# A change to a kernel

A Trainium2 kernel in raw Bass. Each change is traced through the code before it is run; then its result is given, and at the end why.

## The inputs

The reference program's inputs, by name, type and shape:

~~~text
x: float32 [16, 64, 512]
ctx_1024: float32 [16, 1601, 512]
L0_xattn_Wq1: float32 [512, 512]
L0_xattn_Wk1: float32 [512, 512]
L0_xattn_Wv1: float32 [512, 512]
L0_xattn_Wq2: float32 [512, 512]
L0_xattn_Wk2: float32 [512, 512]
L0_xattn_Wv2: float32 [512, 512]
L0_xattn_fc1_w: float32 [512, 512]
L0_xattn_fc1_b: float32 [512]
L0_xattn_fc2_w: float32 [512, 512]
L0_xattn_fc2_b: float32 [512]
L0_xattn_ln1_g: float32 [512]
L0_xattn_ln1_b: float32 [512]
L0_xattn_ln2_g: float32 [512]
L0_xattn_ln2_b: float32 [512]
L0_xattn_ln3_g: float32 [512]
L0_xattn_ln3_b: float32 [512]
L0_attn_W_in: float32 [1536, 512]
L0_attn_conv_w: float32 [768, 4]
L0_attn_conv_b: float32 [768]
L0_attn_W_gates: float32 [1536, 768]
L0_attn_b_gates: float32 [1536]
L0_attn_forget_base: float32 [768]
L0_attn_W_out: float32 [512, 768]
L0_ffn_gate_w: float32 [8, 512]
L0_ffn_gate_proj_w: float32 [8, 1024, 512]
L0_ffn_up_proj_w: float32 [8, 1024, 512]
L0_ffn_down_proj_w: float32 [8, 512, 1024]
~~~

## The kernel

This version passes the check below. Parts that the changes do not touch are left out, as marked.

~~~python
from contextlib import ExitStack
import concourse.bass as bass
from concourse import mybir
from concourse.alu_op_type import AluOpType as ALU
ACT = mybir.ActivationFunctionType
AX_X = mybir.AxisListType.X
F32 = mybir.dt.float32
U32 = mybir.dt.uint32
I16 = mybir.dt.int16
P = 128
B, S, D = 16, 64, 512
T = B * S
NT = T // P
DC = D // P
SK = 1601
KT = SK // P
TAIL = SK - KT * P
KB = KT // 4
HID = 768
HC = HID // P
NE, TOPK, FF = 8, 2, 1024
FC = FF // P
CAP = int(1.25 * T / NE)
SLOTS = TOPK * CAP
NS = -(-SLOTS // P)
LAST = SLOTS - (NS - 1) * P
TRASH = NE * SLOTS
EPS = 1e-5
SCALE = float((D // 16) ** -0.5)
NEG = -1e38
CB = 3
ATANH_TERMS = 9
def dense_groups():
    g = [("m1", c) for c in range(DC)]
    g += [("t0", i) for i in range(NT)]
    g += [("gt", c, h) for h in range(2) for c in range(DC)]
    g += [("e", h) for h in range(2)]
    g += [("v", i) for i in range(NT)]
    g += [("len", h) for h in range(2)]
    g += [("m2", c) for c in range(DC)]
    g += [("pt", i) for i in range(NT)]
    g += [("z", i) for i in range(NT)]
    g += [("t1", i) for i in range(NT)]
    g += [("q", c, h) for h in range(2) for c in range(DC)]
    g += [("z2", i) for i in range(NT)]
    g += [("t2", i) for i in range(NT)]
    g += [("f1", c, h) for h in range(2) for c in range(DC)]
    g += [("f2", i) for i in range(NT)]
    g += [("t4", i) for i in range(NT)]
    g += [("xh", c, h) for c in range(HC) for h in range(2)]
    g += [("ga", c, h) for c in range(HC) for h in range(2)]
    g += [("fg", c, h) for c in range(HC) for h in range(2)]
    g += [("ig", c, h) for h in range(2) for c in range(HC)]
    g += [("wo", i) for i in range(NT)]
    g += [("t5", i) for i in range(NT)]
    g += [("lg",), ("rk",)]
    return g
def perceiver_program(nc, a, out):
    with ExitStack() as ctx:
        def sb(name, shape, dt=F32):
            return ctx.enter_context(nc.sbuf_tensor(name, shape, dt))
        def sem(name):
            return ctx.enter_context(nc.semaphore(name))
        ps = ctx.enter_context(nc.psum_tensor("ps", [P, 8, 512], F32))
# ... lines 65 to 67 left out
        def bank(*g):
            return ps[:, group_at[g][0], :]
        def wait_bank_free(pe, *g):
            k, use = group_at[g]
            if use:
                pe.wait_ge(evacuated[k], use)
        def wait_filled(eng, *g):
            eng.wait_ge(filled[group_at[g][0]], group_at[g][1] + 1)
        def wait_evacuated(eng, *g):
            eng.wait_ge(evacuated[group_at[g][0]], group_at[g][1] + 1)
        def signals_filled(ins, *g):
            ins.then_inc(filled[group_at[g][0]], 1)
        def signals_evacuated(ins, *g):
            ins.then_inc(evacuated[group_at[g][0]], 1)
        xr = sb("xr", [P, NT, D])
        hr = sb("hr", [P, NT, D])
        hT = sb("hT", [P, DC, T])
        ident = sb("ident", [P, P])
# ... lines 86 to 90 left out
        ones = sb("ones", [P, P])
# ... lines 92 to 121 left out
        s_cnt = sb("s_cnt", [S, CB, 8])
        BIG = 34920
        big = sb("big", [P, BIG])
        def at(off, *shape):
            n = 1
            for x in shape:
                n *= x
            assert off + n <= BIG, (off, shape)
            v = big[:, off:off + n]
            if len(shape) == 2:
                v = v.rearrange("p (a b) -> p a b", b=shape[1])
            return v
        wq1T, wk1T, m1 = at(6656, DC, D), at(8704, DC, D), at(10752, DC, D)
        wq2T, wk2T, gT = at(12800, DC, D), at(14848, DC, D), at(16896, DC, T)
        wv1, sP, m2, vv = at(20992, DC, D), at(23040, NT, P), at(24064, DC, D), at(26112, NT, D)
        ne, pad, sT = at(6656, NT, P), at(7680, NT, P), at(16896, NT, P)
        zeros = at(33316, D)
        CW = (KT + 1) * D
        cbuf = [at(j * CW, KT + 1, D) for j in range(CB)]
        cT = [hT[:, :, 0:512], hT[:, :, 512:1024]]
        qT = at(19968, DC, T)
        es = [at(24064 + j * SK, SK) for j in range(CB)]
        pts = at(28867, KT + 1, S)
        qs = [at(29699 + j * 256, DC, S) for j in range(CB)]
        kidx, wv2, kpad = at(30467, 801).bitcast(I16), at(31268, DC, D), at(33316, SK)
        fc1, fc2, f1T = at(6656, DC, D), at(8704, DC, D), at(24064, DC, T)
        wga, win, alp = at(0, HC, 2 * HID), at(13312, DC, 2 * HID), at(13312, HC, T)
        xhc, gel = at(19456, HC, T), at(25600, HC, T)
        bet = [at(9216 + c * T, T) if c < 4 else at(31744 + (c - 4) * T, T) for c in range(HC)]
        wout = hT[:].rearrange("p c t -> p (c t)")[:, 0:HC * D].rearrange("p (c d) -> p c d", d=D)
# ... lines 152 to 154 left out
        EW = 2 * DC * FF + FC * D
        wg = [at(j * EW, DC, FF) for j in range(2)]
        wu = [at(j * EW + DC * FF, DC, FF) for j in range(2)]
        wd = [at(j * EW + 2 * DC * FF, FC, D) for j in range(2)]
        hid = [at(2 * EW + j * FC * SLOTS, FC, SLOTS) for j in range(2)]
        ye = [at(29696 + j * NS * D, NS, D) for j in range(2)]
        yg = [at(32768 + j * 2 * D, TOPK, D) for j in range(2)]
        xe = [hflat[:, j * NS * D:(j + 1) * NS * D].rearrange("p (s d) -> p s d", d=D) for j in range(2)]
        htf = hT[:].rearrange("p c t -> p (c t)")
        xeT = [htf[:, j * DC * SLOTS:(j + 1) * DC * SLOTS].rearrange("p (c s) -> p c s", s=SLOTS)
               for j in range(2)]
        sg = [htf[:, 2560 + j * SLOTS:2560 + (j + 1) * SLOTS] for j in range(2)]
        xs = nc.dram_tensor("xs", (TRASH + TOPK * T, D), F32, kind="Internal").ap()
        ys = nc.dram_tensor("ys", (TRASH, D), F32, kind="Internal").ap()
        x_in = [sem(f"x_in{j}") for j in range(4)]
        consts_in, lnw_in, wq1_in, wq2_in, wv1_in = map(sem, ("consts_in", "lnw_in", "wq1_in", "wq2_in", "wv1_in"))
        wv2_in, fc_in, win_in, wga_in, wout_in = map(sem, ("wv2_in", "fc_in", "win_in", "wga_in", "wout_in"))
# ... lines 172 to 176 left out
        ctx_in = [sem(f"ctx_in{j}") for j in range(CB)]
        q_ready, tp_done, tp_act, tp_dve, e_done, e_evac = map(
            sem, ("q_ready", "tp_done", "tp_act", "tp_dve", "e_done", "e_evac"))
        cnt_ne, cnt_done, len_done, sm_step, exp_done = map(sem, ("cnt_ne", "cnt_done", "len_done", "sm_step", "exp_done"))
        pt_done, pt_evac, o_done, o_evac = map(sem, ("pt_done", "pt_evac", "o_done", "o_evac"))
# ... lines 182 to 194 left out
        LAC_STEPS = 2 + 3 + 2 + 2 * (ATANH_TERMS - 2) + 4
        block = ctx.enter_context(nc.Block())
        @block.sync
        def _(sp):
            def load(dst, src, signal):
                sp.dma_start(dst, src).then_inc(signal, 16)
            def weights(dst, src, signal):
                load(dst, src.rearrange("(c p) n -> p c n", p=P), signal)
# ... lines 203 to 219 left out
            def load_context(n, j):
                rows = a["ctx"][bass.ds(n, 1), :, :].rearrange("o k d -> (o k) d")
                load(cbuf[j][:, 0:KT, :], rows[0:KT * P, :].rearrange("(p k) d -> p k d", k=KT), ctx_in[j])
                load(cbuf[j][0:TAIL, KT, :], rows[KT * P:SK, :], ctx_in[j])
            load_context(0, 0)
            for h in range(2):
                for c in range(DC):
                    wait_evacuated(sp, "q", c, h)
            load_context(1, 1)
            load_context(2, 2)
            with sp.Fori(0, 4) as i:
                for j in range(CB):
                    sp.wait_ge(o_done, i * CB + (j + 1))
                    load_context(i * CB + (CB + j), j)
            sp.wait_ge(o_done, 13)
            load_context(15, 0)
            sp.wait_ge(o_done, 14)
            weights(fc1, a["fc1_w"], fc_in)
            weights(fc2, a["fc2_w"], fc_in)
            sp.wait_ge(o_done, 15)
            weights(win, a["w_inT"], win_in)
            for i in range(NT):
                wait_filled(sp, "f2", i)
            weights(wga, a["w_gatesT"], wga_in)
            for c in range(HC):
                for h in range(2):
                    wait_filled(sp, "ga", c, h)
            weights(wout, a["w_outT"], wout_in)
            def load_expert(n, j):
                one = a["w_gate"][bass.ds(n, 1), :, :].rearrange("o d f -> (o d) f")
                weights(wg[j], one, wgu_in[j])
                one = a["w_up"][bass.ds(n, 1), :, :].rearrange("o d f -> (o d) f")
                weights(wu[j], one, wgu_in[j])
            def load_down(n, j):
                one = a["w_down"][bass.ds(n, 1), :, :].rearrange("o f d -> (o f) d")
                weights(wd[j], one, wd_in[j])
            def load_rows(n, j):
                rows = xs[bass.ds(n * SLOTS, SLOTS), :]
                load(xe[j][:, 0:NS - 1, :], rows[0:(NS - 1) * P, :].rearrange("(s p) d -> p s d", p=P), xe_in[j])
                load(xe[j][0:LAST, NS - 1, :], rows[(NS - 1) * P:SLOTS, :], xe_in[j])
            for c in range(HC):
                for h in range(2):
                    wait_filled(sp, "ig", c, h)
            load_expert(0, 0)
            sp.wait_ge(gated, 2 * HC)
            load_down(0, 0)
            load_expert(1, 1)
            load_down(1, 1)
            sp.wait_ge(scattered, 16 * NT * TOPK)
            load_rows(0, 0)
            load_rows(1, 1)
# ... lines 271 to 284 left out
        def _(pe):
            def product(g, cols, pairs):
                wait_bank_free(pe, *g)
                for k, (lhsT, rhs) in enumerate(pairs):
                    mm = nc.tensor.matmul(bank(*g)[:, 0:cols], lhsT, rhs, start=(k == 0), stop=(k == len(pairs) - 1))
                signals_filled(mm, *g)
            def transpose_rows(g, rows):
                wait_bank_free(pe, *g)
                for c in range(DC):
                    mm = nc.tensor.transpose(bank(*g)[:, c * P:(c + 1) * P], rows[:, c * P:(c + 1) * P], ident[:])
                signals_filled(mm, *g)
            def tok(i):
                return slice(i * P, (i + 1) * P)
            def half(h):
                return slice(h * 512, (h + 1) * 512)
# ... lines 300 to 352 left out
            def transpose_block(n, j, kb, first=False):
                if kb == 0:
                    pe.wait_ge(ctx_in[j], n["ctx"])
                if kb == KB:
                    pe.wait_ge(tp_act, n["n"] * 6 + 5)
                    for d in range(DC):
                        mm = nc.tensor.transpose(ps[:, 0, d * TAIL:(d + 1) * TAIL],
                                                 cbuf[j][0:TAIL, KT, d * P:(d + 1) * P], ident[0:TAIL, 0:TAIL])
                    mm.then_inc(tp_done, 1)
                    return
                for d in range(DC):
                    if d < 2 and not (first and kb == 0):
                        pe.wait_ge(tp_act, n["n"] * 6 + (2 * kb - 1 + d))
                        if d == 0 and kb == 0:
                            pe.wait_ge(tp_dve, n["n"] * 7)
                    if d >= 2 and not (first and kb == 0):
                        pe.wait_ge(tp_dve, n["n"] * 7 + (2 * kb - 1 + d - 2 - (1 if kb == 0 else 0)))
                    for t in range(4):
                        mm = nc.tensor.transpose(ps[:, d, t * P:(t + 1) * P],
                                                 cbuf[j][:, 4 * kb + t, d * P:(d + 1) * P], ident[:])
                    mm.then_inc(tp_done, 1)
            def scores(n, j, kb, first=False):
                if kb == 0:
                    pe.wait_ge(q_ready, n["n"] + 1)
                if kb == KB:
                    pe.wait_ge(tp_dve, n["n"] * 7 + 7)
                else:
                    pe.wait_ge(tp_act, n["n"] * 6 + (2 * kb + 2))
                    pe.wait_ge(tp_dve, n["n"] * 7 + (2 * kb + 2))
                if not (first and kb < 2):
                    pe.wait_ge(e_evac, n["n"] * 4 + (kb - 1))
                w = TAIL if kb == KB else 512
                for d in range(DC):
                    mm = nc.tensor.matmul(ps[0:S, 4 + kb % 2, 0:w], qs[j][:, d, :], cT[kb % 2][:, d, 0:w],
                                          start=(d == 0), stop=(d == DC - 1))
                mm.then_inc(e_done, 1)
            def spread_length(n, j, first=False):
                pe.wait_ge(cnt_done, n["n"] + 1)
                if not first:
                    pe.wait_ge(o_evac, n["n"])
                nc.tensor.matmul(ps[0:S, 7, 256:257], ones[0:1, 0:S], s_cnt[0:1, j, 0:1],
                                 start=True, stop=True).then_inc(len_done, 1)
            def values(b, j):
                pe.wait_ge(sm_step, b["n"] * 9 + 9)
                for t in range(KT + 1):
                    if t == 8:
                        mm.then_inc(pt_done, 1)
                        pe.wait_ge(pt_evac, b["n"] * 3 + 1)
                    m = P if t < KT else TAIL
                    dst, src = ps[0:m, 6, (t % 8) * S:(t % 8 + 1) * S], es[j][0:S, t * P:t * P + m]
                    if t % 8 == 0:
                        mm = nc.tensor.matmul(dst, src, ident[0:S, 0:S], start=True, stop=True)
                    else:
                        mm = nc.tensor.transpose(dst, src, ident[0:S, 0:S])
                mm.then_inc(pt_done, 1)
                pe.wait_ge(pt_evac, b["n"] * 3 + 3)
                for d in range(DC):
                    for t in range(KT + 1):
                        m = P if t < KT else TAIL
                        mm = nc.tensor.matmul(ps[:, 7, d * S:(d + 1) * S], cbuf[j][0:m, t, d * P:(d + 1) * P],
                                              pts[0:m, t, :], start=(t == 0), stop=(t == KT))
                mm.then_inc(o_done, 1)
            def step(n, b, jn, jb, first=False, last=False):
                if not last:
                    transpose_block(n, jn, 0, first)
                    for kb in range(1, KB + 1):
                        transpose_block(n, jn, kb, first)
                        scores(n, jn, kb - 1, first)
                    scores(n, jn, KB, first)
                if not first:
                    values(b, jb)
                if not last:
                    spread_length(n, jn, first)
            def count(n, ctx):
                return {"n": n, "ctx": ctx}
            step(count(0, 32), None, 0, None, first=True)
            with pe.Fori(0, (B - 1) // CB) as i:
                for j in range(CB):
                    jn = (j + 1) % CB
                    step(count(i * CB + (j + 1), i * 32 + (64 if jn == 0 else 32)), count(i * CB + j, None), jn, j)
            step(None, count(B - 1, None), None, 0, last=True)
            pe.wait_ge(wv2_in, 16)
            pe.wait_ge(o_evac, B)
            for i in range(NT):
                product(("z2", i), 512, [(qT[:, d, tok(i)], wv2[:, d, :]) for d in range(DC)])
# ... lines 438 to 485 left out
            W = TOPK * NE
# ... lines 487 to 492 left out
            def slots(s):
                return P if s < NS - 1 else LAST
# ... lines 495 to 531 left out
            def nth(n, half):
                return {"n": n, "half": half}
# ... lines 534 to 542 left out
        def _(act):
            def copy_out(dst, src_bank, g):
                wait_filled(act, *g)
                signals_evacuated(nc.scalar.copy(dst, src_bank), *g)
            def transposed_out(name, i):
                copy_out(hT[:, :, i * P:(i + 1) * P], bank(name, i).rearrange("p (c t) -> p c t", t=P), (name, i))
# ... lines 549 to 572 left out
            def block_out(n, kb, first=False):
                if not (first and kb < 2):
                    act.wait_ge(e_done, n * 4 + (kb - 1))
                for d in range(2):
                    act.wait_ge(tp_done, n * 13 + (4 * kb + d + 1))
                    nc.scalar.copy(cT[kb % 2][:, d, :], ps[:, d, :]).then_inc(tp_act, 1)
            def scores_out(n, j, kb):
                act.wait_ge(e_done, n * 4 + (kb + 1))
                w = TAIL if kb == KB else 512
                nc.scalar.copy(es[j][0:S, kb * 512:kb * 512 + w], ps[0:S, 4 + kb % 2, 0:w]).then_inc(e_evac, 1)
            def probabilities(b, j):
                act.wait_ge(sm_step, b * 9 + 6)
                nc.scalar.activation(es[j][0:S, :], es[j][0:S, :], ACT.Exp, bias=s_cnt[:, j, 5:6], scale=SCALE,
                                     accum_out=s_cnt[:, j, 6:7]).then_inc(exp_done, 1)
            def step(n, b, jn, jb, first=False, last=False):
                if not last:
                    block_out(n, 0, first)
                    block_out(n, 1, first)
                    scores_out(n, jn, 0)
                if not first:
                    probabilities(b, jb)
                if not last:
                    block_out(n, 2)
                    for kb in range(1, KB + 1):
                        scores_out(n, jn, kb)
            step(0, None, 0, None, first=True)
            with act.Fori(0, (B - 1) // CB) as i:
                for j in range(CB):
                    step(i * CB + (j + 1), i * CB + j, (j + 1) % CB, j)
            step(None, B - 1, None, 0, last=True)
            for i in range(NT):
                transposed_out("t2", i)
            for h in range(2):
                for c in range(DC):
                    wait_filled(act, "f1", c, h)
                    signals_evacuated(nc.scalar.activation(f1T[:, c, h * 512:(h + 1) * 512], bank("f1", c, h),
                                                           ACT.Relu, bias=fc1b[:, c:c + 1]), "f1", c, h)
# ... lines 610 to 648 left out
            def silus(n, first=False):
                for f in range(FC):
                    act.wait_ge(gu_done, n * (2 * FC) + (2 * f + 1))
                    if not (first and f < 2):
                        act.wait_ge(hid_done, n * FC + (f - 1))
                    nc.scalar.activation(sg[f % 2], ps[:, f % 2, 0:SLOTS], ACT.Silu).then_inc(silu_done, 1)
            def slots_out(n, j, s):
                m = P if s < NS - 1 else LAST
                act.wait_ge(xt_done, n * NS + (s + 1))
                nc.scalar.copy(xeT[j][:, :, s * P:s * P + m],
                               ps[:, 7, 0:DC * m].rearrange("p (c m) -> p c m", m=m)).then_inc(xt_evac, 1)
# ... lines 660 to 675 left out
        def _(dve):
            V = nc.vector
            def norm_stats(L, i, src):
                n = L * NT + i + 1
                V.bn_stats(stats[:, i, :], src).then_inc(ln_stats, 1)
                dve.wait_ge(ln_stats, n)
                V.bn_aggr(mv[:, i, :], stats[:, i, :]).then_inc(ln_mv, 1)
            def norm_apply(L, i, src):
                dve.wait_ge(ln_rstd, L * NT + i + 1)
                V.tensor_scalar(hr[:, i, :], src, mv[:, i, 0:1], rstd[:, i:i + 1],
                                ALU.subtract, ALU.mult).then_inc(ln_norm, 1)
            def bc(col):
                return col.unsqueeze(2).to_broadcast([P, 4, P])
            def mask4(m):
                return m[:].unsqueeze(1).to_broadcast([P, 4, P])
# ... lines 691 to 699 left out
            def chained(ins):
                steps[0] += 1
                ins.then_inc(sa_step, 1)
                dve.wait_ge(sa_step, steps[0])
# ... lines 704 to 729 left out
            def residual(name, i, into):
                wait_filled(dve, name, i)
                ins = V.tensor_tensor(into, into, bank(name, i), ALU.add)
                signals_evacuated(ins, name, i)
                wait_evacuated(dve, name, i)
# ... lines 735 to 741 left out
            def block_out(n, kb, first=False):
                if not (first and kb < 2):
                    dve.wait_ge(e_done, n * 4 + (kb - 1))
                if kb == KB:
                    dve.wait_ge(tp_done, n * 13 + 13)
                    V.tensor_copy(cT[kb % 2][:, :, 0:TAIL],
                                  ps[:, 0, 0:DC * TAIL].rearrange("p (c t) -> p c t", t=TAIL)).then_inc(tp_dve, 1)
                    return
                for d in range(2, DC):
                    dve.wait_ge(tp_done, n * 13 + (4 * kb + d + 1))
                    V.tensor_copy(cT[kb % 2][:, d, :], ps[:, d, :]).then_inc(tp_dve, 1)
            def count_keys(n, j):
                dve.wait_ge(e_evac, n * 4 + 4)
                V.tensor_scalar(kpad[0:1, :], es[j][0:1, :], 0.0, None, ALU.not_equal,
                                ALU.add, accum_out=s_cnt[0:1, j, 0:1]).then_inc(cnt_done, 1)
            def shift(b, j):
                c = s_cnt
                dve.wait_ge(len_done, b + 1)
                V.tensor_copy(c[:, j, 1:2], ps[0:S, 7, 256:257]).then_inc(sm_step, 1)
                dve.wait_ge(sm_step, b * 9 + 1)
                V.reciprocal(c[:, j, 2:3], c[:, j, 1:2]).then_inc(sm_step, 1)
                V.tensor_scalar(kpad[0:S, :], kidx[0:S, 0:SK], c[:, j, 1:2], NEG, ALU.is_ge, ALU.mult).then_inc(sm_step, 1)
                dve.wait_ge(sm_step, b * 9 + 3)
                V.tensor_tensor(c[:, j, 3:4], c[:, j, 1:2], c[:, j, 2:3], ALU.mult).then_inc(sm_step, 1)
            def shift_max(b, j):
                c = s_cnt
                V.tensor_tensor_reduce(es[j][0:S, :], es[j][0:S, :], kpad[0:S, :], 1.0, -3e38, ALU.add, ALU.max,
                                       c[:, j, 4:5]).then_inc(sm_step, 1)
                dve.wait_ge(sm_step, b * 9 + 5)
                V.tensor_scalar(c[:, j, 5:6], c[:, j, 4:5], -SCALE, None, ALU.mult).then_inc(sm_step, 1)
            def normalise(b, j):
                c = s_cnt
                dve.wait_ge(exp_done, b + 1)
                V.reciprocal(c[:, j, 7:8], c[:, j, 6:7]).then_inc(sm_step, 1)
                dve.wait_ge(sm_step, b * 9 + 7)
                V.tensor_tensor(c[:, j, 7:8], c[:, j, 7:8], c[:, j, 3:4], ALU.mult).then_inc(sm_step, 1)
                dve.wait_ge(sm_step, b * 9 + 8)
                V.tensor_scalar(es[j][0:S, :], es[j][0:S, :], c[:, j, 7:8], None, ALU.mult).then_inc(sm_step, 1)
            def values_out(b, j):
                dve.wait_ge(pt_done, b * 2 + 1)
                V.tensor_copy(pts[:, 0:8, :], ps[:, 6, :].rearrange("p (t q) -> p t q", q=S)).then_inc(pt_evac, 1)
                dve.wait_ge(pt_done, b * 2 + 2)
                V.tensor_copy(pts[:, 8:KT, :], ps[:, 6, 0:(KT - 8) * S].rearrange("p (t q) -> p t q", q=S))\
                    .then_inc(pt_evac, 1)
                V.tensor_copy(pts[0:TAIL, KT, :], ps[0:TAIL, 6, (KT - 8) * S:(KT - 7) * S]).then_inc(pt_evac, 1)
                dve.wait_ge(o_done, b + 1)
                V.tensor_copy(qT[:, :, bass.ds(b * S, S)],
                              ps[:, 7, 0:DC * S].rearrange("p (c q) -> p c q", q=S)).then_inc(o_evac, 1)
            def step(n, b, jn, jb, first=False, last=False):
                if not last:
                    block_out(n, 0, first)
                if not first:
                    shift(b, jb)
                if not last:
                    block_out(n, 1, first)
                if not first:
                    shift_max(b, jb)
                if not last:
                    block_out(n, 2)
                    block_out(n, KB)
                if not first:
                    normalise(b, jb)
                    values_out(b, jb)
                if not last:
                    count_keys(n, jn)
            step(0, None, 0, None, first=True)
            with dve.Fori(0, (B - 1) // CB) as i:
                for j in range(CB):
                    step(i * CB + (j + 1), i * CB + j, (j + 1) % CB, j)
            step(None, B - 1, None, 0, last=True)
# ... lines 812 to 819 left out
            def lac_chained(ins):
                lsteps[0] += 1
                ins.then_inc(lac_step, 1)
                dve.wait_ge(lac_step, lsteps[0])
# ... lines 824 to 899 left out
            def rt_chained(ins):
                rsteps[0] += 1
                ins.then_inc(rt_step, 1)
                dve.wait_ge(rt_step, rsteps[0])
            def over_e(col, n=NT):
                return col.unsqueeze(2).to_broadcast([P, n, NE])
# ... lines 906 to 966 left out
        def _(pool):
            G = nc.gpsimd
# ... lines 969 to 975 left out
            def norm_scale(L, i):
                n = L * NT + i + 1
                pool.wait_ge(ln_mv, n)
                G.tensor_scalar(veps[:, i:i + 1], mv[:, i, 1:2], EPS, None, ALU.add).then_inc(ln_veps, 1)
                pool.wait_ge(ln_veps, n)
                G.tensor_tensor(rstd[:, i:i + 1], veps[:, i:i + 1], consts[:, 0:1], ALU.pow).then_inc(ln_rstd, 1)
# ... lines 982 to 987 left out
            def norms(L, gained):
                for i in range(NT):
                    norm_scale(L, i)
                    if gained and i:
                        gain_and_bias(L, i - 1)
                if gained:
                    gain_and_bias(L, NT - 1)
# ... lines 995 to 997 left out
            for h in range(2):
                for c in range(DC):
                    wait_evacuated(pool, "q", c, h)
            def queries(n, j):
                G.tensor_copy(qs[j], qT[:, :, bass.ds(n * S, S)]).then_inc(q_ready, 1)
            for j in range(CB):
                queries(j, j)
            with pool.Fori(0, (B - 1) // CB - 1) as i:
                for j in range(CB):
                    pool.wait_ge(e_done, i * (4 * CB) + (4 * j + 4))
                    queries(i * CB + (CB + j), j)
            pool.wait_ge(e_done, 4 * (B - CB))
            queries(B - 1, 0)
# ... lines 1011 to 1039 left out
_OUT = "out"
def kernel(**inputs):
# ... lines 1042 to 1046 left out
    def cols(w, n):
        return np.ascontiguousarray(w.reshape(n, P).T)
    rows, keys = np.arange(P)[:, None], np.arange(P)[None, :]
# ... lines 1050 to 1052 left out
    kidx = np.concatenate([(np.arange(P)[None, :] * KT + np.arange(KT)[:, None]).reshape(-1), np.arange(KT * P, SK)])
# ... lines 1054 to 1076 left out
    a = {k: nc.dram_tensor("in_" + k, x.shape, mybir.dt.from_np(x.dtype), kind="ExternalInput").ap() for k, x in arrays.items()}
    out = nc.dram_tensor(_OUT, (T, D), F32, kind="ExternalOutput").ap()
# ... lines 1079 to 1082 left out
~~~

## The check

Each version is built for the chip and then run in the instruction-level simulator with its race detector on. The run must end, and the outputs must be finite and agree with the reference within bounds. A version can fail by a data race, a semaphore race, a deadlock, NaN or inf, wrong values, a read of memory that it has not written, or a refusal by the build. The simulator fills memory that was never written with NaN and refuses most reads of bytes that still belong to an earlier tile.

## Change 1, to the kernel above

~~~diff
--- before.py
+++ after.py
@@ -6,6 +6,7 @@
 AX_X = mybir.AxisListType.X
 F32 = mybir.dt.float32
 U32 = mybir.dt.uint32
+F32R = mybir.dt.float32r
 I16 = mybir.dt.int16
 P = 128
 B, S, D = 16, 64, 512
@@ -28,7 +29,7 @@
 EPS = 1e-5
 SCALE = float((D // 16) ** -0.5)
 NEG = -1e38
-CB = 3
+CB = 2
 ATANH_TERMS = 9
 def dense_groups():
     g = [("m1", c) for c in range(DC)]
@@ -79,9 +80,11 @@
             ins.then_inc(filled[group_at[g][0]], 1)
         def signals_evacuated(ins, *g):
             ins.then_inc(evacuated[group_at[g][0]], 1)
+        BIG = 39272
+        base = -(-nc.sbuf_base // 32) * 32
+        big = sb("big", [P, BIG])
         xr = sb("xr", [P, NT, D])
         hr = sb("hr", [P, NT, D])
-        hT = sb("hT", [P, DC, T])
         ident = sb("ident", [P, P])
         own = sb("own", [P, P])
         cmask = sb("cmask", [P, P])
@@ -120,8 +123,6 @@
         scat = sb("scat", [P, NT * TOPK], U32)
         gath = sb("gath", [P, NT * TOPK], U32)
         s_cnt = sb("s_cnt", [S, CB, 8])
-        BIG = 34920
-        big = sb("big", [P, BIG])
         def at(off, *shape):
             n = 1
             for x in shape:
@@ -131,39 +132,47 @@
             if len(shape) == 2:
                 v = v.rearrange("p (a b) -> p a b", b=shape[1])
             return v
+        def rounded(name, off, *shape):
+            n = 1
+            for x in shape:
+                n *= x
+            assert off + n <= BIG, (off, shape)
+            return nc.alloc_sbuf_tensor_at(name, [P, *shape], F32R, offset=base + 4 * off)
+        HT = 34920
+        hT = at(HT, DC, T)
         wq1T, wk1T, m1 = at(6656, DC, D), at(8704, DC, D), at(10752, DC, D)
-        wq2T, wk2T, gT = at(12800, DC, D), at(14848, DC, D), at(16896, DC, T)
-        wv1, sP, m2, vv = at(20992, DC, D), at(23040, NT, P), at(24064, DC, D), at(26112, NT, D)
-        ne, pad, sT = at(6656, NT, P), at(7680, NT, P), at(16896, NT, P)
-        zeros = at(33316, D)
+        wq2T, wk2T, gT = at(12800, DC, D), at(14848, DC, D), at(27712, DC, T)
+        wv1, sP, m2, vv = at(31808, DC, D), at(33856, NT, P), at(21504, DC, D), at(17408, NT, D)
+        ne, pad, sT = at(6656, NT, P), at(7680, NT, P), at(8704, NT, P)
+        zeros = at(24300, D)
         CW = (KT + 1) * D
         cbuf = [at(j * CW, KT + 1, D) for j in range(CB)]
-        cT = [hT[:, :, 0:512], hT[:, :, 512:1024]]
-        qT = at(19968, DC, T)
-        es = [at(24064 + j * SK, SK) for j in range(CB)]
-        pts = at(28867, KT + 1, S)
-        qs = [at(29699 + j * 256, DC, S) for j in range(CB)]
-        kidx, wv2, kpad = at(30467, 801).bitcast(I16), at(31268, DC, D), at(33316, SK)
-        fc1, fc2, f1T = at(6656, DC, D), at(8704, DC, D), at(24064, DC, T)
-        wga, win, alp = at(0, HC, 2 * HID), at(13312, DC, 2 * HID), at(13312, HC, T)
-        xhc, gel = at(19456, HC, T), at(25600, HC, T)
-        bet = [at(9216 + c * T, T) if c < 4 else at(31744 + (c - 4) * T, T) for c in range(HC)]
-        wout = hT[:].rearrange("p c t -> p (c t)")[:, 0:HC * D].rearrange("p (c d) -> p c d", d=D)
+        qT = at(13312, DC, T)
+        es = [at(17408 + j * (SK + 1), SK) for j in range(CB)]
+        pts = at(20612, KT + 1, S)
+        qs = [rounded(f"qs{j}", 21448 + j * DC * P, DC, P) for j in range(CB)]
+        qf = at(39016, DC, S)
+        osb = at(22472, D)
+        kpad, kidx, wv2 = at(23240, SK), at(24848, 801).bitcast(I16), at(25656, DC, D)
+        cT = [[rounded(f"cT{j}{part}", (HT, 27712)[j] + part * DC * 512, DC, 512) for part in range(2)]
+              for j in range(2)]
+        fc1, fc2, f1T = at(0, DC, D), at(2048, DC, D), at(17408, DC, T)
+        wout, wga, win, alp = at(0, HC, D), at(4096, HC, 2 * HID), at(27712, DC, 2 * HID), at(27712, HC, T)
+        xhc, gel = at(13312, HC, T), at(19456, HC, T)
+        bet = [at(o, T) for o in (25600, 26624, 33856, HT, HT + 1024, HT + 2048)]
         hflat = hr[:].rearrange("p i d -> p (i d)")
         raw = [hflat[:, j * T:(j + 1) * T] for j in range(2)]
         sgi = [hflat[:, 2 * T + j * 512:2 * T + (j + 1) * 512] for j in range(2)]
         EW = 2 * DC * FF + FC * D
-        wg = [at(j * EW, DC, FF) for j in range(2)]
-        wu = [at(j * EW + DC * FF, DC, FF) for j in range(2)]
-        wd = [at(j * EW + 2 * DC * FF, FC, D) for j in range(2)]
-        hid = [at(2 * EW + j * FC * SLOTS, FC, SLOTS) for j in range(2)]
-        ye = [at(29696 + j * NS * D, NS, D) for j in range(2)]
+        wg = [at(3072 + j * EW, DC, FF) for j in range(2)]
+        wu = [at(3072 + j * EW + DC * FF, DC, FF) for j in range(2)]
+        wd = [at(3072 + j * EW + 2 * DC * FF, FC, D) for j in range(2)]
+        hid = [at(27648 + j * FC * SLOTS, FC, SLOTS) for j in range(2)]
+        ye = [at(j * NS * D, NS, D) for j in range(2)]
         yg = [at(32768 + j * 2 * D, TOPK, D) for j in range(2)]
         xe = [hflat[:, j * NS * D:(j + 1) * NS * D].rearrange("p (s d) -> p s d", d=D) for j in range(2)]
-        htf = hT[:].rearrange("p c t -> p (c t)")
-        xeT = [htf[:, j * DC * SLOTS:(j + 1) * DC * SLOTS].rearrange("p (c s) -> p c s", s=SLOTS)
-               for j in range(2)]
-        sg = [htf[:, 2560 + j * SLOTS:2560 + (j + 1) * SLOTS] for j in range(2)]
+        xeT = [at(HT + j * DC * SLOTS, DC, SLOTS) for j in range(2)]
+        sg = [at(HT + 2560 + j * SLOTS, SLOTS) for j in range(2)]
         xs = nc.dram_tensor("xs", (TRASH + TOPK * T, D), F32, kind="Internal").ap()
         ys = nc.dram_tensor("ys", (TRASH, D), F32, kind="Internal").ap()
         x_in = [sem(f"x_in{j}") for j in range(4)]
@@ -174,11 +183,12 @@
             sem, ("ln_stats", "ln_mv", "ln_veps", "ln_rstd", "ln_norm", "ln_gain", "ln_out"))
         res_sum, res_half = sem("res_sum"), sem("res_half")
         sa_step, sa_cnt, sa_shift, sa_exp, sa_prob = map(sem, ("sa_step", "sa_cnt", "sa_shift", "sa_exp", "sa_prob"))
-        ctx_in = [sem(f"ctx_in{j}") for j in range(CB)]
-        q_ready, tp_done, tp_act, tp_dve, e_done, e_evac = map(
-            sem, ("q_ready", "tp_done", "tp_act", "tp_dve", "e_done", "e_evac"))
+        ctx_in = [[sem(f"ctx_in{j}_{kb}") for kb in range(KB + 1)] for j in range(CB)]
+        q_high, q_ready, tp_done, tp_high, tp_low, e_done, e_high, e_evac = map(
+            sem, ("q_high", "q_ready", "tp_done", "tp_high", "tp_low", "e_done", "e_high", "e_evac"))
         cnt_ne, cnt_done, len_done, sm_step, exp_done = map(sem, ("cnt_ne", "cnt_done", "len_done", "sm_step", "exp_done"))
-        pt_done, pt_evac, o_done, o_evac = map(sem, ("pt_done", "pt_evac", "o_done", "o_evac"))
+        pt_done, pt_evac, pv_done, o_copied, o_done, o_evac = map(
+            sem, ("pt_done", "pt_evac", "pv_done", "o_copied", "o_done", "o_evac"))
         conv_step, conv_done, lac_step, lac_done = map(sem, ("conv_step", "conv_done", "lac_step", "lac_done"))
         alpha_done, square_done, alpha_reset, beta_done = map(sem, ("alpha_done", "square_done", "alpha_reset", "beta_done"))
         rec_step, gated = sem("rec_step"), sem("gated")
@@ -217,33 +227,34 @@
             weights(wk2T, a["wk2T"], wq2_in)
             load(lnw[:], a["lnw"].partition_broadcast(P), lnw_in)
             weights(wv2, a["wv2"], wv2_in)
-            def load_context(n, j):
+            def load_context(n, j, kb):
                 rows = a["ctx"][bass.ds(n, 1), :, :].rearrange("o k d -> (o k) d")
-                load(cbuf[j][:, 0:KT, :], rows[0:KT * P, :].rearrange("(p k) d -> p k d", k=KT), ctx_in[j])
-                load(cbuf[j][0:TAIL, KT, :], rows[KT * P:SK, :], ctx_in[j])
-            load_context(0, 0)
+                if kb == KB:
+                    load(cbuf[j][0:TAIL, KT, :], rows[KT * P:SK, :], ctx_in[j][kb])
+                else:
+                    load(cbuf[j][:, 4 * kb:4 * kb + 4, :],
+                         rows[0:KT * P, :].rearrange("(p k) d -> p k d", k=KT)[:, 4 * kb:4 * kb + 4, :], ctx_in[j][kb])
+            for kb in range(KB + 1):
+                load_context(0, 0, kb)
             for h in range(2):
                 for c in range(DC):
                     wait_evacuated(sp, "q", c, h)
-            load_context(1, 1)
-            load_context(2, 2)
-            with sp.Fori(0, 4) as i:
+            for kb in range(KB + 1):
+                load_context(1, 1, kb)
+            with sp.Fori(0, B // CB - 1) as i:
                 for j in range(CB):
-                    sp.wait_ge(o_done, i * CB + (j + 1))
-                    load_context(i * CB + (CB + j), j)
-            sp.wait_ge(o_done, 13)
-            load_context(15, 0)
-            sp.wait_ge(o_done, 14)
+                    for kb in range(KB + 1):
+                        sp.wait_ge(pv_done, i * (CB * (KB + 1)) + (j * (KB + 1) + kb + 1))
+                        load_context(i * CB + (CB + j), j, kb)
+            sp.wait_ge(pv_done, (B - 1) * (KB + 1))
             weights(fc1, a["fc1_w"], fc_in)
             weights(fc2, a["fc2_w"], fc_in)
-            sp.wait_ge(o_done, 15)
+            sp.wait_ge(e_done, B * (KB + 1))
             weights(win, a["w_inT"], win_in)
+            sp.wait_ge(pv_done, B * (KB + 1))
+            weights(wga, a["w_gatesT"], wga_in)
             for i in range(NT):
                 wait_filled(sp, "f2", i)
-            weights(wga, a["w_gatesT"], wga_in)
-            for c in range(HC):
-                for h in range(2):
-                    wait_filled(sp, "ga", c, h)
             weights(wout, a["w_outT"], wout_in)
             def load_expert(n, j):
                 one = a["w_gate"][bass.ds(n, 1), :, :].rearrange("o d f -> (o d) f")
@@ -263,6 +274,8 @@
             load_expert(0, 0)
             sp.wait_ge(gated, 2 * HC)
             load_down(0, 0)
+            for i in range(NT):
+                wait_filled(sp, "wo", i)
             load_expert(1, 1)
             load_down(1, 1)
             sp.wait_ge(scattered, 16 * NT * TOPK)
@@ -350,54 +363,46 @@
             for h in range(2):
                 for c in range(DC):
                     wait_evacuated(pe, "q", c, h)
-            def transpose_block(n, j, kb, first=False):
-                if kb == 0:
-                    pe.wait_ge(ctx_in[j], n["ctx"])
+            def transpose_block(n, landed, j, kb, first=False):
+                pe.wait_ge(ctx_in[j][kb], landed)
                 if kb == KB:
-                    pe.wait_ge(tp_act, n["n"] * 6 + 5)
+                    pe.wait_ge(tp_low, n * 13 + 9)
                     for d in range(DC):
                         mm = nc.tensor.transpose(ps[:, 0, d * TAIL:(d + 1) * TAIL],
                                                  cbuf[j][0:TAIL, KT, d * P:(d + 1) * P], ident[0:TAIL, 0:TAIL])
                     mm.then_inc(tp_done, 1)
                     return
                 for d in range(DC):
-                    if d < 2 and not (first and kb == 0):
-                        pe.wait_ge(tp_act, n["n"] * 6 + (2 * kb - 1 + d))
-                        if d == 0 and kb == 0:
-                            pe.wait_ge(tp_dve, n["n"] * 7)
-                    if d >= 2 and not (first and kb == 0):
-                        pe.wait_ge(tp_dve, n["n"] * 7 + (2 * kb - 1 + d - 2 - (1 if kb == 0 else 0)))
+                    if kb:
+                        pe.wait_ge(tp_low, n * 13 + (4 * kb - 3 + d))
+                    elif d == 0 and not first:
+                        pe.wait_ge(tp_low, n * 13)
                     for t in range(4):
                         mm = nc.tensor.transpose(ps[:, d, t * P:(t + 1) * P],
                                                  cbuf[j][:, 4 * kb + t, d * P:(d + 1) * P], ident[:])
                     mm.then_inc(tp_done, 1)
             def scores(n, j, kb, first=False):
                 if kb == 0:
-                    pe.wait_ge(q_ready, n["n"] + 1)
-                if kb == KB:
-                    pe.wait_ge(tp_dve, n["n"] * 7 + 7)
-                else:
-                    pe.wait_ge(tp_act, n["n"] * 6 + (2 * kb + 2))
-                    pe.wait_ge(tp_dve, n["n"] * 7 + (2 * kb + 2))
+                    pe.wait_ge(q_ready, n + 1)
+                pe.wait_ge(tp_low, n * 13 + min(4 * kb + 4, 13))
                 if not (first and kb < 2):
-                    pe.wait_ge(e_evac, n["n"] * 4 + (kb - 1))
-                w = TAIL if kb == KB else 512
+                    pe.wait_ge(e_evac, n * 4 + (kb - 1))
+                w = TAIL + 1 if kb == KB else 512
                 for d in range(DC):
-                    mm = nc.tensor.matmul(ps[0:S, 4 + kb % 2, 0:w], qs[j][:, d, :], cT[kb % 2][:, d, 0:w],
-                                          start=(d == 0), stop=(d == DC - 1))
+                    for part in range(2):
+                        mm = nc.tensor.matmul(ps[:, 4 + kb % 2, 0:w], qs[j][:, d, :], cT[kb % 2][part][:, d, 0:w],
+                                              start=(d == 0 and part == 0), stop=(d == DC - 1 and part == 1))
                 mm.then_inc(e_done, 1)
-            def spread_length(n, j, first=False):
-                pe.wait_ge(cnt_done, n["n"] + 1)
-                if not first:
-                    pe.wait_ge(o_evac, n["n"])
-                nc.tensor.matmul(ps[0:S, 7, 256:257], ones[0:1, 0:S], s_cnt[0:1, j, 0:1],
+            def spread_length(n, j):
+                pe.wait_ge(cnt_done, n + 1)
+                nc.tensor.matmul(ps[0:S, 6, 256:257], ones[0:1, 0:S], s_cnt[0:1, j, 0:1],
                                  start=True, stop=True).then_inc(len_done, 1)
             def values(b, j):
-                pe.wait_ge(sm_step, b["n"] * 9 + 9)
+                pe.wait_ge(sm_step, b * 9 + 9)
                 for t in range(KT + 1):
                     if t == 8:
                         mm.then_inc(pt_done, 1)
-                        pe.wait_ge(pt_evac, b["n"] * 3 + 1)
+                        pe.wait_ge(pt_evac, b * 3 + 1)
                     m = P if t < KT else TAIL
                     dst, src = ps[0:m, 6, (t % 8) * S:(t % 8 + 1) * S], es[j][0:S, t * P:t * P + m]
                     if t % 8 == 0:
@@ -405,32 +410,42 @@
                     else:
                         mm = nc.tensor.transpose(dst, src, ident[0:S, 0:S])
                 mm.then_inc(pt_done, 1)
-                pe.wait_ge(pt_evac, b["n"] * 3 + 3)
+                for t in range(KT + 1):
+                    if t == 8:
+                        pe.wait_ge(pt_evac, b * 3 + 3)
+                    m = P if t < KT else TAIL
+                    mm = nc.tensor.matmul(ps[0:S, 7, :], pts[0:m, t, :], cbuf[j][0:m, t, :],
+                                          start=(t == 0), stop=(t == KT))
+                    if t % 4 == 3 or t == KT:
+                        mm.then_inc(pv_done, 1)
+            def transpose_output(b):
+                pe.wait_ge(o_copied, b + 1)
                 for d in range(DC):
-                    for t in range(KT + 1):
-                        m = P if t < KT else TAIL
-                        mm = nc.tensor.matmul(ps[:, 7, d * S:(d + 1) * S], cbuf[j][0:m, t, d * P:(d + 1) * P],
-                                              pts[0:m, t, :], start=(t == 0), stop=(t == KT))
+                    dst, src = ps[:, 6, d * S:(d + 1) * S], osb[0:S, d * P:(d + 1) * P]
+                    if d == 0:
+                        mm = nc.tensor.matmul(dst, src, ident[0:S, 0:S], start=True, stop=True)
+                    else:
+                        mm = nc.tensor.transpose(dst, src, ident[0:S, 0:S])
                 mm.then_inc(o_done, 1)
-            def step(n, b, jn, jb, first=False, last=False):
+            def step(n, landed, b, jn, jb, first=False, last=False):
                 if not last:
-                    transpose_block(n, jn, 0, first)
+                    transpose_block(n, landed, jn, 0, first)
                     for kb in range(1, KB + 1):
-                        transpose_block(n, jn, kb, first)
+                        transpose_block(n, landed, jn, kb, first)
                         scores(n, jn, kb - 1, first)
                     scores(n, jn, KB, first)
                 if not first:
                     values(b, jb)
                 if not last:
-                    spread_length(n, jn, first)
-            def count(n, ctx):
-                return {"n": n, "ctx": ctx}
-            step(count(0, 32), None, 0, None, first=True)
-            with pe.Fori(0, (B - 1) // CB) as i:
-                for j in range(CB):
-                    jn = (j + 1) % CB
-                    step(count(i * CB + (j + 1), i * 32 + (64 if jn == 0 else 32)), count(i * CB + j, None), jn, j)
-            step(None, count(B - 1, None), None, 0, last=True)
+                    spread_length(n, jn)
+                if not first:
+                    transpose_output(b)
+            step(0, 16, None, 0, None, first=True)
+            with pe.Fori(0, B // CB - 1) as i:
+                step(i * CB + 1, i * 16 + 16, i * CB, 1, 0)
+                step(i * CB + 2, i * 16 + 32, i * CB + 1, 0, 1)
+            step(B - 1, 16 * (B // CB), B - 2, 1, 0)
+            step(None, None, B - 1, None, 1, last=True)
             pe.wait_ge(wv2_in, 16)
             pe.wait_ge(o_evac, B)
             for i in range(NT):
@@ -573,13 +588,18 @@
             def block_out(n, kb, first=False):
                 if not (first and kb < 2):
                     act.wait_ge(e_done, n * 4 + (kb - 1))
-                for d in range(2):
+                if kb == KB:
+                    act.wait_ge(tp_done, n * 13 + 13)
+                    nc.scalar.copy(cT[kb % 2][0][:, :, 0:TAIL],
+                                   ps[:, 0, 0:DC * TAIL].rearrange("p (c t) -> p c t", t=TAIL)).then_inc(tp_high, 1)
+                    return
+                for d in range(DC):
                     act.wait_ge(tp_done, n * 13 + (4 * kb + d + 1))
-                    nc.scalar.copy(cT[kb % 2][:, d, :], ps[:, d, :]).then_inc(tp_act, 1)
-            def scores_out(n, j, kb):
+                    nc.scalar.copy(cT[kb % 2][0][:, d, :], ps[:, d, :]).then_inc(tp_high, 1)
+            def scores_high(n, j, kb):
                 act.wait_ge(e_done, n * 4 + (kb + 1))
                 w = TAIL if kb == KB else 512
-                nc.scalar.copy(es[j][0:S, kb * 512:kb * 512 + w], ps[0:S, 4 + kb % 2, 0:w]).then_inc(e_evac, 1)
+                nc.scalar.copy(es[j][0:S, kb * 512:kb * 512 + w], ps[S:P, 4 + kb % 2, 0:w]).then_inc(e_high, 1)
             def probabilities(b, j):
                 act.wait_ge(sm_step, b * 9 + 6)
                 nc.scalar.activation(es[j][0:S, :], es[j][0:S, :], ACT.Exp, bias=s_cnt[:, j, 5:6], scale=SCALE,
@@ -588,18 +608,24 @@
                 if not last:
                     block_out(n, 0, first)
                     block_out(n, 1, first)
-                    scores_out(n, jn, 0)
+                    scores_high(n, jn, 0)
                 if not first:
                     probabilities(b, jb)
                 if not last:
                     block_out(n, 2)
-                    for kb in range(1, KB + 1):
-                        scores_out(n, jn, kb)
+                    scores_high(n, jn, 1)
+                    block_out(n, KB)
+                    scores_high(n, jn, 2)
+                    scores_high(n, jn, 3)
+                if not first:
+                    act.wait_ge(pv_done, b * (KB + 1) + (KB + 1))
+                    nc.scalar.copy(osb[0:S, :], ps[0:S, 7, :]).then_inc(o_copied, 1)
             step(0, None, 0, None, first=True)
-            with act.Fori(0, (B - 1) // CB) as i:
-                for j in range(CB):
-                    step(i * CB + (j + 1), i * CB + j, (j + 1) % CB, j)
-            step(None, B - 1, None, 0, last=True)
+            with act.Fori(0, B // CB - 1) as i:
+                step(i * CB + 1, i * CB, 1, 0)
+                step(i * CB + 2, i * CB + 1, 0, 1)
+            step(B - 1, B - 2, 1, 0)
+            step(None, B - 1, None, 1, last=True)
             for i in range(NT):
                 transposed_out("t2", i)
             for h in range(2):
@@ -739,17 +765,23 @@
                     norm_apply(1, i - 1, hr[:, i - 1, :])
             norm_apply(1, NT - 1, hr[:, NT - 1, :])
             dve.wait_ge(xs_zeroed, 16)
-            def block_out(n, kb, first=False):
-                if not (first and kb < 2):
-                    dve.wait_ge(e_done, n * 4 + (kb - 1))
+            def block_out(n, kb):
                 if kb == KB:
-                    dve.wait_ge(tp_done, n * 13 + 13)
-                    V.tensor_copy(cT[kb % 2][:, :, 0:TAIL],
-                                  ps[:, 0, 0:DC * TAIL].rearrange("p (c t) -> p c t", t=TAIL)).then_inc(tp_dve, 1)
+                    dve.wait_ge(tp_high, n * 13 + 13)
+                    V.tensor_tensor(cT[kb % 2][1][:, :, 0:TAIL],
+                                    ps[:, 0, 0:DC * TAIL].rearrange("p (c t) -> p c t", t=TAIL),
+                                    cT[kb % 2][0][:, :, 0:TAIL].bitcast(F32), ALU.subtract).then_inc(tp_low, 1)
                     return
-                for d in range(2, DC):
-                    dve.wait_ge(tp_done, n * 13 + (4 * kb + d + 1))
-                    V.tensor_copy(cT[kb % 2][:, d, :], ps[:, d, :]).then_inc(tp_dve, 1)
+                for d in range(DC):
+                    dve.wait_ge(tp_high, n * 13 + (4 * kb + d + 1))
+                    V.tensor_tensor(cT[kb % 2][1][:, d, :], ps[:, d, :], cT[kb % 2][0][:, d, :].bitcast(F32),
+                                    ALU.subtract).then_inc(tp_low, 1)
+            def scores_out(n, j, kb):
+                dve.wait_ge(e_high, n * 4 + (kb + 1))
+                w = TAIL if kb == KB else 512
+                cols = slice(kb * 512, kb * 512 + w)
+                V.tensor_tensor(es[j][0:S, cols], es[j][0:S, cols], ps[0:S, 4 + kb % 2, 0:w], ALU.add)\
+                    .then_inc(e_evac, 1)
             def count_keys(n, j):
                 dve.wait_ge(e_evac, n * 4 + 4)
                 V.tensor_scalar(kpad[0:1, :], es[j][0:1, :], 0.0, None, ALU.not_equal,
@@ -757,7 +789,7 @@
             def shift(b, j):
                 c = s_cnt
                 dve.wait_ge(len_done, b + 1)
-                V.tensor_copy(c[:, j, 1:2], ps[0:S, 7, 256:257]).then_inc(sm_step, 1)
+                V.tensor_copy(c[:, j, 1:2], ps[0:S, 6, 256:257]).then_inc(sm_step, 1)
                 dve.wait_ge(sm_step, b * 9 + 1)
                 V.reciprocal(c[:, j, 2:3], c[:, j, 1:2]).then_inc(sm_step, 1)
                 V.tensor_scalar(kpad[0:S, :], kidx[0:S, 0:SK], c[:, j, 1:2], NEG, ALU.is_ge, ALU.mult).then_inc(sm_step, 1)
@@ -784,31 +816,41 @@
                 V.tensor_copy(pts[:, 8:KT, :], ps[:, 6, 0:(KT - 8) * S].rearrange("p (t q) -> p t q", q=S))\
                     .then_inc(pt_evac, 1)
                 V.tensor_copy(pts[0:TAIL, KT, :], ps[0:TAIL, 6, (KT - 8) * S:(KT - 7) * S]).then_inc(pt_evac, 1)
+            def output_out(b):
                 dve.wait_ge(o_done, b + 1)
                 V.tensor_copy(qT[:, :, bass.ds(b * S, S)],
-                              ps[:, 7, 0:DC * S].rearrange("p (c q) -> p c q", q=S)).then_inc(o_evac, 1)
+                              ps[:, 6, 0:DC * S].rearrange("p (c q) -> p c q", q=S)).then_inc(o_evac, 1)
             def step(n, b, jn, jb, first=False, last=False):
                 if not last:
-                    block_out(n, 0, first)
+                    block_out(n, 0)
                 if not first:
                     shift(b, jb)
                 if not last:
-                    block_out(n, 1, first)
+                    block_out(n, 1)
+                    scores_out(n, jn, 0)
                 if not first:
                     shift_max(b, jb)
                 if not last:
                     block_out(n, 2)
+                    scores_out(n, jn, 1)
                     block_out(n, KB)
+                    scores_out(n, jn, 2)
                 if not first:
                     normalise(b, jb)
+                if not last:
+                    scores_out(n, jn, 3)
+                if not first:
                     values_out(b, jb)
                 if not last:
                     count_keys(n, jn)
+                if not first:
+                    output_out(b)
             step(0, None, 0, None, first=True)
-            with dve.Fori(0, (B - 1) // CB) as i:
-                for j in range(CB):
-                    step(i * CB + (j + 1), i * CB + j, (j + 1) % CB, j)
-            step(None, B - 1, None, 0, last=True)
+            with dve.Fori(0, B // CB - 1) as i:
+                step(i * CB + 1, i * CB, 1, 0)
+                step(i * CB + 2, i * CB + 1, 0, 1)
+            step(B - 1, B - 2, 1, 0)
+            step(None, B - 1, None, 1, last=True)
             dve.wait_ge(lnw_in, 16)
             for i in range(NT):
                 residual("z2", i, hr[:, i, :])
@@ -999,15 +1041,17 @@
                 for c in range(DC):
                     wait_evacuated(pool, "q", c, h)
             def queries(n, j):
-                G.tensor_copy(qs[j], qT[:, :, bass.ds(n * S, S)]).then_inc(q_ready, 1)
+                G.tensor_copy(qf, qT[:, :, bass.ds(n * S, S)]).then_inc(q_high, 1)
+                pool.wait_ge(q_high, n * 2 + 1)
+                G.tensor_tensor(qs[j][:, :, 0:S], qf, qf, ALU.max).then_inc(q_high, 1)
+                pool.wait_ge(q_high, n * 2 + 2)
+                G.tensor_tensor(qs[j][:, :, S:P], qf, qs[j][:, :, 0:S].bitcast(F32), ALU.subtract).then_inc(q_ready, 1)
             for j in range(CB):
                 queries(j, j)
-            with pool.Fori(0, (B - 1) // CB - 1) as i:
+            with pool.Fori(0, B // CB - 1) as i:
                 for j in range(CB):
                     pool.wait_ge(e_done, i * (4 * CB) + (4 * j + 4))
                     queries(i * CB + (CB + j), j)
-            pool.wait_ge(e_done, 4 * (B - CB))
-            queries(B - 1, 0)
             norms(2, True)
             norms(3, True)
             norms(4, False)
~~~

### Trace

1. The diff, in order:
 - Header: adds `F32R`; `CB` goes 3 to 2.
 - `big` grows to 39272 columns and moves first; `hT` becomes a view at 34920.
 - Views are re-placed; `qs` and `cT` become float32r tensors at `base + 4 * off`; `qf` and `osb` are new.
 - Semaphores: `ctx_in[j][kb]`, `q_high`, `tp_high`, `tp_low`, `e_high`, `pv_done`, `o_copied`; `tp_act` and `tp_dve` go.
 - SP: context loads in four chunks; weight and expert loads have new waits.
 - PE: two-part scores on all 128 rows, length in bank 6, output as [64, 512] in bank 7, then `transpose_output` in bank 6.
 - ACT: copies high parts, score rows 64 to 127, and `osb`.
 - DVE: subtracts low parts, adds score halves, `output_out` last.
 - Pool: `queries` splits q into high and low.

2. Constants: KT=12, TAIL=65, KB=3, SLOTS=320, NS=3. Attention map: cbuf 0..6656..13312, qT ..17408, es 17408..19009 and 19010..20611, pts 20612..21444, qs 21448..22472, osb ..22984, kpad 23240..24841, kidx 24848..25649, wv2 25656..27704, cT[1] 27712..31808, cT[0] 34920..39016, qf ..39272. Nothing overlaps. Net SBUF growth is about 1 KiB; hidden allocations prevent a total.

3. Do early tenants collide with late ones? vv 17408..21504 and m2 21504..23552 are last read by the products z and q. SP, PE and Pool wait for all q evacuations before batch 1 loads, transposes and queries. In the attention map `zeros` 24300..24812 lies under kpad only, and `dve.wait_ge(xs_zeroed, 16)` precedes it. Closed as far as printed.

4. Context chunks. `ctx_in[j][kb]` gains 16 per load. Buffer 0 at n=0 needs 16. Trip i=0: n=1 needs 16, n=2 needs 32. Trip i=3: n=7 needs 64 (loads 1,3,5,7), n=8 needs 80 (0,2,4,6,8). Last, n=15 needs 128, eight loads. SP's wait is `i*8 + (j*4+kb+1)`; values increments at t=3,7,11,12, four per batch. Reload of n=2 chunk 0 waits 1, the completion of keys 0..3 for batch 0, and the transposes of that buffer were earlier on PE. Only one load per semaphore is in flight. The last reload, i=6, is n=15.

5. Banks 0..3. PE block kb bank d waits `4*kb-3+d`: kb=1,d=0 gives 1, the low subtraction of block 0 bank 0; kb=2,d=3 gives 8; the tail waits 9, bank 0 of block 2. A new batch waits n*13. DVE reads after `tp_high`, so ACT and DVE do not meet in a bank. Thirteen increments each per batch: 12+1.

6. cT reuse. ACT block kb waits e_done n*4+kb-1: kb=2 needs score 0 finished; kb=0 of n=1 needs 3, the former block 2; kb=1 needs 4, the former tail. DVE writes part 1 behind the corresponding high copy. Scores wait 4, 8, 12, 13 low increments. Does `w = TAIL + 1` read unwritten bytes? Column 65 of cT[1] was filled by block 1 in both parts; the result column 65 is not copied. Finite stale data, harmless.

7. Arithmetic. qs columns 0..63 hold rounded q, 64..127 the remainder. PSUM rows 0..63 get high q and 64..127 low q, both times both key parts. ACT writes the lower rows to es, and DVE adds the upper half after `e_high`. The split recovers q·k closely. A zero key still gives exactly zero, so `not_equal` counts correctly. Both halves of qs are written before `q_ready`. Each DVE op has one PSUM input, and Pool touches only SBUF. Both matmul operands are float32r, written by engines under those names.

8. Query counts: `q_high` gains two per n, waits 2n+1 and 2n+2, with no foreign increments. qf is overwritten by the next copy without waiting for the last subtraction; each Q7 core serves its own partitions in sequence, as the Trainium skill's GPSIMD page states, so this same-partition reuse holds. qs[j] reuse waits for 4 scores of its old batch. Trips 7×2 plus 2 make 16.

9. Score banks 4, 5: scores kb waits e_evac 4n+kb-1, which is kb-2's addition, itself behind `e_high`. es[j] reuse by n: scores(n) follow values(n-2) on PE, so `e_done` covers the reads.

10. Bank 6, the riskiest. Values' second half waits pt_evac 3b+1, and its products wait 3b+3, so `spread_length` at column 256 finds it evacuated. `transpose_output(b)` then writes columns 0..255; start clears bits, not data, so column 256 survives. Can DVE's `shift(n)` read column 256 during those transposes? DVE runs `output_out(b)`, waiting `o_done`, before the next step's shift. Can values(b+1) overwrite before `output_out(b)` is read? It waits `sm_step` 9(b+1)+9, raised by `normalise(b+1)`, later on the strict FIFO DVE queue and after many waited DVE results. The direct `o_evac` wait is gone, but this chain orders it.

11. Bank 7 and osb: values(b+1) follows `o_copied` b+1 on PE. ACT's next osb copy waits for all four `pv_done` of b+1, after PE's transpose read of osb. pts[0:8] is covered by the 3b+1 wait, the rest by 3b+3 at t=8. The output is [query, feature], transposed to the qT layout.

12. Deadlock, middle step n, b=n-1. PE T0,T1,S0 need DVE blocks 0; ACT H0 needs S0; DVE out0 needs H0 and frees shift_max, which frees ACT's exp, then block 2. PE T2,S1 need block 1 and the previous e_evac. T3 needs block 2 bank 0; S2 needs out0; S3 needs out1 and tail 13. DVE's out2 and normalise precede values; out3 needs H3 from S3, already issued ahead of values. count_keys then frees spread_length; ACT osb frees transpose_output, and DVE output_out follows. No cycle. Last step: only exp, values and output.

13. Later phases. fc1, fc2 at 0..4096 wait pv_done 60, batch 14's last buffer-0 read. win 27712..33856 waits e_done 64. wga 4096..13312 waits pv_done 64. wout 0..3072 waits all f2. Expert 0 gate and up 3072..11264 wait for ig; down to 15360 waits `gated`, covering xhc. Expert 1, 15360..27648, lies on gel, hence the added wait for wo. hid 27648..32768, yg ..34816, ye 0..3072 are disjoint. bet[3:] sits in hT; its writers are in omitted lines, whose group order (ga before fg, ig) fits, but is not confirmed here.

14. No fault emerges. The riskiest new access is bank 6's three uses, closed by `output_out` behind `o_done` before `shift`, and by values' wait on `sm_step`. Residual risk lies in the omitted bet writers, the SBUF total and whether `base` equals big's address. The forecast is a pass.

Verdict before the run: it passes the check (chance of passing: 82 in 100).

### Result

The version was refused by the build.

~~~text
AssertionError: tensor_tensor on nc.gpsimd: max with in0 dt.float32, in1 dt.float32 and out dt.float32r has no Pool-engine datapath: with a floating-point out the Pool engine runs only pow, or add, subtract and mult on floating-point inputs (neuron-cc: NCC_IBIR766 "the Pool engine only supports pow/add/subtract/mult for float TensorTensor", or NCC_IXCG966 / NCC_IXCG083 when in0 is a 32- or 64-bit integer); use nc.vector.tensor_tensor
  line 1123, in kernel: perceiver_program(nc, a, out)
  line 1008, in perceiver_program: @block.gpsimd
  line 1050, in _: queries(j, j)
  line 1046, in queries: G.tensor_tensor(qs[j][:, :, 0:S], qf, qf, ALU.max).then_inc(q_high, 1)
~~~

## Trying a fix

The message refuses the second instruction of `queries`, line 1046: a Pool `tensor_tensor` with `ALU.max`, both inputs float32, output float32r. For a floating-point output it allows only pow, or add, subtract and mult. The failure comes at the first call, `queries(j, j)`, while the kernel is being built, so no count or wait is involved. The change introduced `max(qf, qf)` as an identity whose only purpose is to write `qf` rounded into `qs[j][:, :, 0:S]`. A repair has to supply an identity in an allowed operation, keep the float32r output and raise `q_high` once. Multiplying by the immediate 1.0 on Pool does this and needs no second tensor; moving it to DVE would need new ordering. The third instruction uses `ALU.subtract`, which is allowed. No other printed Pool line uses max.

~~~diff
--- before.py
+++ after.py
@@ -1044,5 +1044,5 @@
                 G.tensor_copy(qf, qT[:, :, bass.ds(n * S, S)]).then_inc(q_high, 1)
                 pool.wait_ge(q_high, n * 2 + 1)
-                G.tensor_tensor(qs[j][:, :, 0:S], qf, qf, ALU.max).then_inc(q_high, 1)
+                G.tensor_scalar(qs[j][:, :, 0:S], qf, 1.0, None, ALU.mult).then_inc(q_high, 1)
                 pool.wait_ge(q_high, n * 2 + 2)
                 G.tensor_tensor(qs[j][:, :, S:P], qf, qs[j][:, :, 0:S].bitcast(F32), ALU.subtract).then_inc(q_ready, 1)
~~~

The new line has the form of `norm_scale`'s Pool `tensor_scalar`, with mult for add. Product by 1.0 keeps every value except for the rounding to float32r, and the subtraction still forms the remainder. `q_high` keeps two increments per query, and no space is added. The risks are a rule on float32r outputs of `tensor_scalar`, and faults in the run that the build refusal hid, such as bank 6's uses or the later phases in left-out lines. A pass is likelier. Chance of passing: 77 in 100.

The patched version failed with a data race.

~~~text
RaceCondition: Single-core race (core 0)
WRITE(big) without proper synchronization with prior op READ(big) which is Pool instruction #60, but this WRITE is only synchronized with Pool instructions through #59.
Prior Instruction I-5056 :  PL TensorTensor wait:S[q_high]>=2 out=[dt.float32r@qs0_49_set+64:[[512, 128], [128, 4], [1, 64]]] in=[dt.float32@big_set+39016:[[39272, 128], [1, 256]], dt.float32@qs0_49_set:[[512, 128], [128, 4], [1, 64]]] op=AluOpType.subtract  update:S[q_ready]++1
Current Instruction I-5057 :  PL TensorCopy out=[dt.float32@big_set+39016:[[39272, 128], [1, 256]]] in=[dt.float32@big_set+13376:[[39272, 128], [1024, 4], [1, 64]]]  update:S[q_high]++1
~~~

### A second try, on top of the first

The first fault is gone: the build completes and the run starts, and a race that the refusal hid now shows. Pool's copy I-5057 writes `qf` (`big` at 39016) while the prior Pool instruction #60, the subtraction I-5056 that reads those bytes, is not known to be finished. I-5056 is in `queries(0, 0)` and waits `q_high` 2; I-5057 opens `queries(1, 1)`. Nothing between them waits for the subtraction, whose completion raises `q_ready`, so the copy is synchronized only through #59. Step 8 of the trace saw this reuse and excused it by partition ownership, which the check does not accept as ordering. The repair is a wait on `q_ready` n+1 at the end of `queries`. That covers consecutive calls, in the loop as well; a second buffer would only postpone the reuse.

~~~diff
--- before.py
+++ after.py
@@ -1047,4 +1047,5 @@
                 pool.wait_ge(q_high, n * 2 + 2)
                 G.tensor_tensor(qs[j][:, :, S:P], qf, qs[j][:, :, 0:S].bitcast(F32), ALU.subtract).then_inc(q_ready, 1)
+                pool.wait_ge(q_ready, n + 1)
             for j in range(CB):
                 queries(j, j)
~~~

Each subtraction is the (n+1)th increment of `q_ready`, so the wait is met by Pool's own earlier instruction and cannot deadlock. It orders the read of `qf` before the next copy, and the next increment after the wait. PE's count is unchanged. Other reuses, of `osb`, `pts`, `cT` and bank 6, have chains through another engine's counts. What remains are faults in the later phases, whose lines are partly left out, and the numerical bounds. Chance of passing: 77 in 100.

The patched version passed the check.

The run confirms that `tensor_scalar` with mult builds here with a float32r output and that the added wait ends the race; the patched version was not run on a chip. The patch cures both faults for the check and keeps the split scores. It gives up any overlap of one query's subtraction with the next copy. The second try's "a second buffer would only postpone the reuse" is false: with one `qf` per `j`, the printed `e_done` waits precede each reuse.

## Why change 1 failed

The rule that decides the refusal comes from the message and concerns the operation, with the engine and dtypes as given. The GPSIMD page's engine table lists elementwise add/mul/max as work for VectorE rather than GPSIMD, which does not show whether each operation is available on Pool. Before the change `queries` was one `tensor_copy` straight into `qs[j]`: it had neither the maximum nor a staging buffer.

The second rule is that the check wants a wait that shows the read finished, or an explicit drain, between a Pool read and the next Pool write of the same bytes; queue order alone does not count. Before the change `queries` rewrote each `qs[j]` only behind an `e_done` wait. On a chip the GPSIMD page has a core start the next instruction once its share of the last is finished. All these operands cover 128 partitions, so each core meets only its own, as step 8 argues. By that page each core finishes its read of `qf` before its next write even without the wait, so the second try only quiets the check. The first try is the one that removes the build's refusal.

On a chip. The build refuses this version, so no program exists and nothing reaches a chip.

The trace in hindsight. Step 7 is where the operation was accepted. It states "Pool touches only SBUF" and "Both matmul operands are float32r", which tests memory and dtype but not the opcode. The passing kernel's printed Pool `tensor_tensor` uses only `ALU.pow`; `max` there was new and needed its own legality check.

Step 8 found the second place, the rewrite of `qf` "without waiting for the last subtraction", and let it stand on how the cores share partitions. The run's check asks for a semaphore there, so the missing wait should have lowered the forecast. Step 14 then named bank 6 as the riskiest place, and its "No fault emerges" is false for both the build and the check.

Step 7's "lower rows" and "upper half" can be read either way. ACT copies `ps[S:P, ...]`, rows 64 to 127, into `es`, and DVE adds `ps[0:S, ...]`; step 1 names ACT's rows by number. The sum is the same on either reading.

Step 14's residual risks, the `bet` writers, the SBUF total and `base`, are not what the messages name, and the patched version passed with them unchanged.

To carry over. When a change adds a Pool `tensor_tensor` with a floating-point output, check its ALU operation against pow, add, subtract and mult, besides its memory and dtypes. An operation chosen only to pass a value through and round it needs that check as well. When a change adds a staging buffer that Pool both reads and rewrites, look for a wait, direct or through another engine's count, that shows the last read finished before the next write; under this check queue order on Pool is not enough.
